# A change to a kernel

A Trainium2 kernel in raw Bass. Each change is traced through the code before it is run; then its result is given, and at the end why.

## The inputs

From the reference program:

~~~python
kernel_name = 'mk_macaron_d1_jaxref_r4_12f82f'
_drawn_inputs = setup_inputs
def setup_inputs(seed: int=0):
    np.random.seed(seed)
    _w = jnp.asarray
    def _L0_attn_setup():
        import jax, jax.numpy as jnp
        import numpy as np
        import math
        B, T, E, H = (4, 512, 256, 16)
        D = E // H
        rng = jax.random.key(seed)
        k1, k2, k3, k4, k5 = jax.random.split(rng, 5)
        scale_w = 1.0 / math.sqrt(E)
        return {'query': jax.random.normal(k1, (B, T, E), jnp.float32), 'key': jax.random.normal(k2, (B, T, E), jnp.float32), 'value': jax.random.normal(k3, (B, T, E), jnp.float32), 'in_proj_weight': jax.random.normal(k4, (3 * E, E), jnp.float32) * scale_w, 'out_proj_weight': jax.random.normal(k5, (E, E), jnp.float32) * scale_w}
    _L0_attn_in = _L0_attn_setup()
    def _L0_ffn_setup():
        import jax, jax.numpy as jnp
        import numpy as np
        E = 8
        K = 2
        D = 256
        B, N = (4, 1024)
        DC = 128
        key = jax.random.key(seed)
        ks = jax.random.split(key, 6)
        x = jax.random.normal(ks[0], (B, N, D), jnp.float32)
        cond = jax.random.normal(ks[1], (B, N, DC), jnp.float32)
        mask = jnp.ones((B, N), jnp.float32)
        W_shared = jax.random.normal(ks[2], (D, D), jnp.float32) * 0.02
        W_expert = jax.random.normal(ks[3], (D, D), jnp.float32) * 0.02
        W_gate = jax.random.normal(ks[4], (D, E - 1), jnp.float32) * 0.02
        bias = jnp.zeros((D,), jnp.float32)
        return dict(x=x, cond=cond, mask=mask, W_shared=W_shared, W_expert=W_expert, W_gate=W_gate, bias=bias)
    _L0_ffn_in = _L0_ffn_setup()
    _d = {'L0_attn_query': _L0_attn_in['query'], 'L0_attn_key': _L0_attn_in['key'], 'L0_attn_value': _L0_attn_in['value'], 'L0_attn_in_proj_weight': _L0_attn_in['in_proj_weight'], 'L0_attn_out_proj_weight': _L0_attn_in['out_proj_weight'], 'L0_ffn_cond': _L0_ffn_in['cond'], 'L0_ffn_mask': _L0_ffn_in['mask'], 'L0_ffn_W_shared': _L0_ffn_in['W_shared'], 'L0_ffn_W_expert': _L0_ffn_in['W_expert'], 'L0_ffn_W_gate': _L0_ffn_in['W_gate'], 'L0_ffn_bias': _L0_ffn_in['bias']}
    _x0 = _d['L0_attn_query']
    _d['L0_attn_query'] = jax.random.normal(jax.random.fold_in(jax.random.key(seed), 1), (8, 1024, 256), dtype=_x0.dtype)
    del _x0
    return _d
def setup_inputs(seed=0):
    import zlib
    import numpy as np
    out = dict(_drawn_inputs(seed))
    spreads = {'L0_ffn_bias': (0.0, 0.1)}
    factors = {}
    for name, (base, spread) in spreads.items():
        noise = np.random.default_rng([zlib.crc32(name.encode()), seed]).standard_normal(out[name].shape)
        drawn = base * np.exp(spread * noise) if base else spread * noise
        out[name] = jnp.asarray(drawn.astype(out[name].dtype))
    for name, factor in factors.items():
        out[name] = (out[name] * factor).astype(out[name].dtype)
    return out
~~~

## The kernel

This version passes the check below. Parts that the changes do not touch are left out, as marked.

~~~python
from contextlib import ExitStack
import concourse.bass as bass
from concourse import mybir
F32 = mybir.dt.float32
F32R = mybir.dt.float32r
BF16 = mybir.dt.bfloat16
ALU = mybir.AluOpType
ACT = mybir.ActivationFunctionType
AX = mybir.AxisListType
P = 128
B, T, E = 8, 1024, 256
H, D = 16, 16
NEXP = 7
EPS = 1e-5
CHUNK = 512
TPC = CHUNK // P
NCHUNK = B * T // CHUNK
KC = E // P
GH = 4
NG = B * H // GH
GPB = H // GH
KT = T // P
BANK = 512
YL = E + NEXP + 1
W_QK, W_V, W_SH, W_EX, W_OUT = 0, 2 * E, 3 * E, 4 * E, 4 * E + YL
WCOLS = W_OUT + E
W_FFN, W_QKV, W_PROJ = slice(W_SH, W_OUT), slice(W_QK, W_SH), slice(W_OUT, WCOLS)
HALF = P // 2
TERMS = ((0, 0), (0, 1), (1, 0))
# ... lines 30 to 55 stand in the diff
    [(7, 0, 512, 0)],
    [(6, 0, 512, 0)],
    [(5, 0, 512, 0)],
    [(4, 0, 512, 0)],
    [(2, 0, 384, 0), (0, 0, 128, 384)],
    [(6, 512, 384, 0), (4, 512, 128, 384)],
# ... lines 62 to 70 stand in the diff
    def sb(self, name, shape, dt=F32):
        return self.ctx.enter_context(self.nc.sbuf_tensor(name, shape, dt))
    def sem(self, name):
        return self.ctx.enter_context(self.nc.semaphore(name))
class Chain:
    def __init__(self, eng, sem, base):
        self.eng, self.sem, self.base, self.n = eng, sem, base, 0
    def __call__(self, ins):
        ins.then_inc(self.sem, 1)
        self.n += 1
        self.eng.wait_ge(self.sem, self.base + self.n)
class Hold:
    COLS = 8
    def __init__(self, ar):
        self.dve_out = ar.sb("hold_dve", [P, self.COLS])
        self.pool_out = ar.sb("hold_pool", [P, self.COLS])
    def dve(self, dve, col):
        dve.memset(self.dve_out[:, col:col + 1], 0.0)
    def pool(self, pool, col, zero):
        pool.tensor_tensor(self.pool_out[:, col:col + 1], zero[:, 0:1], zero[:, 1:2], ALU.add)
def project(pe, out, lh, ll, rh, rl):
    terms = [(a[ch], b[ch]) for ch in range(KC) for a, b in ((lh, rh), (lh, rl), (ll, rh))]
    for n, (a, b) in enumerate(terms):
        last = pe.matmul(out, a, b, start=(n == 0), stop=(n == len(terms) - 1))
    return last
def pairs(eng, lo, hi, step):
    if (hi - lo) % 2:
        step(lo)
        lo += 1
    with loop(eng, 0, (hi - lo) // 2) as r:
        for k in range(2):
            step(r * 2 + (lo + k))
def turns(eng, lo, hi, step):
    if (hi - lo) % 2:
        step(lo, lo % 2)
        lo += 1
    with loop(eng, 0, (hi - lo) // 2) as r:
        for k in range(2):
            step(r * 2 + (lo + k), (lo + k) % 2)
def loop(eng, lo, hi):
    return eng.bass.Fori(lo, hi, engines=(eng.engine,), hint_back_edge=True)
GATE_LINKS = 10
class Ffn:
    def __init__(self, ar, name, w, banks, zero, col=0):
        self.w, self.banks, self.hold = w, banks, ar.hold
        sb, sem = (lambda n, s, d=F32: ar.sb(f"{name}_{n}", s, d)), (lambda n: ar.sem(f"{name}_{n}"))
        self.stats = sb("stats", [P, TPC, 6])
        self.mv = sb("mv", [P, TPC, 2])
        self.veps = sb("veps", [P, TPC])
        self.nmean = sb("nmean", [P, TPC])
        self.zero, self.col = zero, col
        self.rstd = sb("rstd", [P, TPC])
        self.nbias = sb("nbias", [P, TPC])
        self.xn = sb("xn", [P, TPC, E])
        self.xh = sb("xh", [P, KC, CHUNK], F32R)
        self.xl = sb("xl", [P, KC, CHUNK], F32R)
        self.bn_done = sem("bn_done")
        self.mv_ready = sem("mv_ready")
        self.pool_chain = sem("pool_chain")
        self.xn_ready = sem("xn_ready")
        self.t_ready = sem("t_ready")
        self.xh_ready = sem("xh_ready")
        self.xl_ready = sem("xl_ready")
    def dve_stats(self, dve, k, t, x):
        dve.bn_stats(self.stats[:, t, :], x[:, t, :]).then_inc(self.bn_done, 1)
    def dve_aggregate(self, dve, k, first=False):
        dve.wait_ge(self.bn_done, k * TPC + TPC)
        if not first:
            dve.wait_ge(self.xn_ready, k * TPC)
        self.hold.dve(dve, self.col)
        for t in range(TPC):
            dve.bn_aggr(self.mv[:, t, :], self.stats[:, t, :]).then_inc(self.mv_ready, 1)
    def pool_rstd(self, pool, k, mhalf, first=False):
        ch = Chain(pool, self.pool_chain, k * 4)
        pool.wait_ge(self.mv_ready, k * TPC + TPC)
        if not first:
            pool.wait_ge(self.xn_ready, k * TPC)
        pool.tensor_tensor(self.nmean[:], self.zero[:], self.mv[:, :, 0], ALU.subtract).then_inc(self.pool_chain, 1)
        ch.n += 1
        ch(pool.tensor_scalar(self.veps[:], self.mv[:, :, 1], EPS, None, ALU.add))
        ch(pool.tensor_tensor(self.rstd[:], self.veps[:], mhalf[:], ALU.pow))
        pool.tensor_tensor(self.nbias[:], self.nmean[:], self.rstd[:], ALU.mult).then_inc(self.pool_chain, 1)
    def act_normalise(self, act, k, x, first=False, tiles=range(TPC)):
# ... lines 154 to 160 left out
    def pe_transpose(self, pe, k, ident, src=None):
        src = self.xn if src is None else src
        for ch in range(KC):
            for t in range(TPC):
                if ch == 0:
                    pe.wait_ge(self.xn_ready, k * TPC + t + 1)
                last = pe.transpose(self.banks["T"][ch][:, t * P:(t + 1) * P],
                                    src[:, t, ch * P:(ch + 1) * P], ident[:])
            last.then_inc(self.t_ready, 1)
    def act_high(self, act, k):
        for ch in range(KC):
            act.wait_ge(self.t_ready, k * KC + ch + 1)
            act.copy(self.xh[:, ch, :], self.banks["T"][ch][:]).then_inc(self.xh_ready, 1)
# ... lines 174 to 183 left out
class Experts:
    def __init__(self, ar, name, w, banks, ln, turns=1):
        self.w, self.banks, self.ln, self.turns = w, banks, ln, turns
        sb, sem = (lambda n, s, d=F32: ar.sb(f"{name}_{n}", s, d)), (lambda n: ar.sem(f"{name}_{n}"))
# ... lines 188 to 220 left out
    def act_tile(self, act, k, t, first=False, turn=0):
# ... lines 222 to 225 left out
    def dve_tile(self, dve, k, t, turn=0):
        dve.wait_ge(self.ffn_ready, k * TPC + t + 1)
        dve.wait_ge(self.xb_ready, k * TPC + t + 1)
        dve.scalar_tensor_tensor(out=self.acc[turn][:, t, :], in0=self.banks["F"][t % 2][0][:, 0:E], scalar=0.5,
                                 in1=self.xb[:, t, :], op0=ALU.mult, op1=ALU.add).then_inc(self.acc_ready, 1)
# ... lines 231 to 236 left out
    def dve_gate(self, dve, k):
# ... lines 238 to 241 left out
        for t in range(TPC):
            last = dve.max(self.top[:, t, :], self.ex[:, t, :])
            if t < TPC - 1:
                last.then_inc(self.gate_chain, 1)
                ch.n += 1
        ch(last)
        ch(dve.tensor_tensor(self.den[:], self.top[:, :, 0], self.top[:, :, 1], ALU.add))
        ch(dve.reciprocal(self.rden[:], self.den[:]))
        ch(dve.tensor_tensor(self.w2[:], self.top[:, :, 0:2], self.rden[:].unsqueeze(2).to_broadcast([P, TPC, 2]), ALU.mult))
        ch(dve.tensor_tensor(self.wsum[:], self.w2[:, :, 0], self.w2[:, :, 1], ALU.add))
        assert ch.n == GATE_LINKS
    def act_exp(self, act, k):
        act.wait_ge(self.gate_chain, k * GATE_LINKS + 2)
        act.activation(self.ex[:, :, 0:NEXP], self.dl[:], ACT.Exp, scale=2.0).then_inc(self.ex_ready, 1)
    def dve_out(self, dve, k, t, out, turn=0):
        if t == 0:
            dve.wait_ge(self.acc_ready, k * TPC + TPC)
        dve.scalar_tensor_tensor(out=out[:, t, :], in0=self.yl[turn][:, t, 0:E], scalar=self.wsum[:, t:t + 1],
                                 in1=self.acc[turn][:, t, :], op0=ALU.mult, op1=ALU.add).then_inc(self.out_ready, 1)
    def pool_xb(self, pool, k, x, hbias, first=False):
        for t in range(TPC):
            if not first:
                pool.wait_ge(self.acc_ready, k * TPC - TPC + t + 1)
            pool.tensor_tensor(self.xb[:, t, :], x[:, t, :], hbias[:], ALU.add).then_inc(self.xb_ready, 1)
# ... lines 266 to 268 left out
class Ahead:
    GROUPS = 2
    STACK = 16 * 2 * 2 * len(TERMS)
    def __init__(self, ar):
        self.qs = [ar.sb(f"qs{n}", [P, PAIRS, T], F32R) for n in range(self.GROUPS)]
        self.ks = [ar.sb(f"ks{n}", [P, PAIRS, T], F32R) for n in range(self.GROUPS)]
        self.mask = ar.sb("mask", [P, BANK])
        self.stacked = [ar.sem(f"stacked{n}") for n in range(NBUF)]
        self.ready = ar.sem("mask_ready")
    def load(self, sp, scratch, i, qs, ks, sem):
        b, gg = i // GPB, i % GPB
        for n, parts in enumerate(TERMS):
            for kind, dst in ((0, qs), (1, ks)):
                src = scratch["qk_b"][bass.ds(b, 1), kind, parts[kind], bass.ds(gg, 1)].rearrange(
                    "a o (g s) d n -> s (a o d) g n", s=2)
                for half in range(2):
                    row = half * HALF + n * D
                    sp.dma_start(dst[row:row + D, :, :].bitcast(F32), src[half]).then_inc(sem, 16)
    def pool_mask(self, pool):
        chain = Chain(pool, self.ready, 0)
        chain(pool.memset(self.mask[:], 0.0))
        diag = self.mask[:, BANK - P:BANK]
        chain(pool.affine_select(out=diag, in_=diag, compare_op=ALU.is_ge, fill=MASKED, base=0,
                                 pattern=[[-1, P]], channel_multiplier=1))
class First:
# ... lines 294 to 302 left out
    def load_num(self, sp, scratch, c):
        for ch in range(KC):
            heads = bass.ds(c // 2 * H + ch * (H // KC), H // KC)
            sp.dma_start(self.num[:, ch, :], scratch["o_rows"][heads, 0:D, bass.ds(c % 2, 1)].rearrange(
                "h d f n -> h d (f n)")).then_inc(self.o_loaded, 16)
    def load_rden(self, sp, scratch, c):
        for ch in range(KC):
            heads = bass.ds(c // 2 * H + ch * (H // KC), H // KC)
            sp.dma_start(self.rden[:, ch, :], scratch["r"][heads, bass.ds(c % 2 * CHUNK, CHUNK)].unsqueeze(1).to_broadcast(
                [H // KC, D, CHUNK])).then_inc(self.o_loaded, 16)
    def load_x1(self, sp, scratch, c):
        sp.dma_start(self.x1[:], scratch["x1"][bass.ds(c, 1)].rearrange("a p t e -> p (a t) e")).then_inc(self.x1_loaded, 16)
def stage_a(nc, psum, const, io, scratch, ahead):
    ident, mhalf, zero, hbias, wh, wl, hold = const
    with ExitStack() as ctx:
        ar = Arena(nc, ctx, hold)
        banks = {"T": psum[0:2], "F": [psum[2:4], psum[4:6]], "Q": psum[6:8]}
# ... lines 320 to 349 left out
        def _(sp):
            def load_weights(names, sem):
                for name in names:
                    src, col = io["weights"][name]
                    n = src.shape[1]
                    sp.dma_start(stage[:, :, col:col + n], src.rearrange("(k p) n -> p k n", p=P)).then_inc(sem, 16)
# ... lines 356 to 386 left out
            for g in range(ahead.GROUPS):
                c = NCHUNK - 1 - ahead.GROUPS + g
                step(c, True, c < NCHUNK - 2)
                ahead.load(sp, scratch, g, ahead.qs[g], ahead.ks[g], ahead.stacked[g])
# ... lines 391 to 421 left out
        def _(act):
            act.preload_act_table(ACT.Exp)
            def high_weights(cols):
                act.copy(wh[:, :, cols], stage[:, :, cols]).then_inc(wh_ready, 1)
# ... lines 426 to 431 left out
            def high(c, j, first):
                kind, i = PROJ[j]
                act.wait_ge(qkv_ready, c * QKV + j + 1)
                if kind == "v":
                    if not first:
                        act.wait_ge(v_stored, c * 16)
                    act.copy(v[:, 2 * i:2 * i + 2, :], proj_bank[j][:].rearrange("p (t e) -> p t e", t=2)).then_inc(qh_ready, 1)
# ... lines 439 to 525 left out
                    low(c - 1, 1)
                if nxt:
                    ln1.dve_low(dve, c + 1)
                if prev:
                    low(c - 1, 2)
                    low(c - 1, 3)
            dve.wait_ge(x_loaded, 16)
            for t in range(TPC):
                ln1.dve_stats(dve, 0, t, x)
            ln1.dve_aggregate(dve, 0, first=True)
            low_weights(W_FFN, 1)
            dve.wait_ge(brow_loaded, 16)
            dve.tensor_scalar(hbias[:], brow[:], 0.5, None, ALU.mult).then_inc(b_ready, 1)
            ln1.dve_low(dve, 0)
            step(FIRST, False, True)
            low_weights(W_QKV, 2)
            low_weights(W_PROJ, 3)
            with loop(dve, 1, NCHUNK - 1) as c:
                step(c, True, True)
            step(NCHUNK - 1, True, False)
            ln2.dve_low(dve, NCHUNK - 1)
            for i in range(NQK):
                low(NCHUNK - 1, i)
        @block.tensor
        def _(pe):
            def qkv(c, js, first=False, last=False):
                th, tl = ln2.whole()
                for j in js:
                    kind, i = PROJ[j]
                    if j == 0:
                        pe.wait_ge(ln2.xl_ready, c * KC + KC)
                        if first:
                            pe.wait_ge(wl_ready, 3)
                    if last:
                        pe.wait_ge(ql_ready, c * NQK)
                        pe.wait_ge(qh_ready, c * QKV)
                    elif j in (0, 2):
                        pe.wait_ge(ffn.yl_ready, c * TPC + TPC + 3 + j // 2)
                        pe.wait_ge(ffn.acc_ready, c * TPC + TPC + 3 + j // 2)
                    elif j == 4 and not first:
                        pe.wait_ge(ql_ready, c * NQK)
                    bank = proj_bank[j]
                    if kind == "qk":
                        cols = slice(W_QK + i * P, W_QK + (i + 1) * P)
                        project(pe, bank[:], [wh[:, ch, cols] for ch in range(KC)], [wl[:, ch, cols] for ch in range(KC)],
                                th, tl).then_inc(qkv_ready, 1)
                    else:
                        cols = slice(W_V, W_V + E)
                        for t in (2 * i, 2 * i + 1):
                            lh, ll = ln2.tile(t)
                            done = project(pe, bank[:, (t % 2) * E:(t % 2 + 1) * E], lh, ll,
                                           [wh[:, ch, cols] for ch in range(KC)], [wl[:, ch, cols] for ch in range(KC)])
                        done.then_inc(qkv_ready, 1)
            def step(c, prev, nxt, prev_first=False):
                if prev and not prev_first:
                    pe.wait_ge(ql_ready, c * NQK - 2 * NQK + 2)
                ffn.pe_tile(pe, c, 0)
                if prev and not prev_first:
                    pe.wait_ge(qh_ready, c * QKV - 2 * QKV + 4)
                ffn.pe_tile(pe, c, 1)
                ffn.pe_tile(pe, c, 2)
                if prev:
                    ln2.pe_transpose(pe, c - 1, ident)
                ffn.pe_tile(pe, c, 3)
                if prev:
                    qkv(c - 1, range(PROJ_EARLY), prev_first)
                if nxt:
                    ln1.pe_transpose(pe, c + 1, ident)
                if prev:
                    qkv(c - 1, range(PROJ_EARLY, QKV), prev_first)
            pe.wait_ge(c_ready, 5)
            ln1.pe_transpose(pe, 0, ident)
            pe.wait_ge(wl_ready, 1)
            step(FIRST, False, True)
            step(1, True, True, True)
            pairs(pe, 2, NCHUNK - 1, lambda c: step(c, True, True))
            step(NCHUNK - 1, True, False)
            ln2.pe_transpose(pe, NCHUNK - 1, ident)
            qkv(NCHUNK - 1, range(QKV), last=True)
def stage_b(nc, psum, const, scratch, ahead, chunk):
# ... lines 606 to 612 stand in the diff
        ones = ar.sb("b_ones", [2, PAIRS, T])
# ... lines 614 to 622 stand in the diff
        den = ar.sb("b_den", [EARLY, T])
        z_ready = ar.sem("b_z_ready")
        ones_ready = ar.sem("b_ones_ready")
        ones_placed = ar.sem("b_ones_placed")
        v_loaded = ar.sem("b_v_loaded")
        vx_ready = ar.sem("b_vx_ready")
        m_tile = ar.sem("b_m_tile")
        m_read = ar.sem("b_m_read")
        m_chain = ar.sem("b_m_chain")
        m_turned = ar.sem("b_m_turned")
        m_out = ar.sem("b_m_out")
        m_placed = [ar.sem(f"b_m_placed{n}") for n in range(NBUF)]
        s_tile = ar.sem("b_s_tile")
        p_ready = ar.sem("b_p_ready")
        p_masked = ar.sem("b_p_masked")
        pv_done = ar.sem("b_pv_done")
        o_out = ar.sem("b_o_out")
        o_stored = [ar.sem(f"b_o_stored{n}") for n in range(2)]
        den_loaded = ar.sem("b_den_loaded")
        r_ready = ar.sem("b_r_ready")
        r_stored = ar.sem("b_r_stored")
        ND = len(DIAG_SLOTS)
        class Group:
            def __init__(self, r, k):
                if isinstance(r, int):
                    r, k = 0, NBUF * r + k
                self.r, self.k, self.buf = r, k, k % NBUF
            def at(self, per, more=0):
                return self.r * (NBUF * per) + (self.k * per + more)
            def turn(self, per, more=0):
                return self.r * per + (self.k // NBUF * per + more)
            def next(self, n):
                return Group(self.r, self.k + n) if not isinstance(self.r, int) else Group(0, self.k + n)
# ... lines 656 to 663 stand in the diff
            return slice(h % 2 * HALF, h % 2 * HALF + n)
        def groups(eng, step):
            step(Group(0, 0), False)
            with loop(eng, 0, (NG - 2) // NBUF) as r:
                for k in range(1, NBUF + 1):
                    step(Group(r, k), False)
            step(Group(0, NG - 1), True)
        assert (NG - 2) % NBUF == 0
        block = ctx.enter_context(nc.Block())
        @block.sync
        def _(sp):
            def load(g):
                ahead.load(sp, scratch, g.at(1) % NG, qs[g.buf], ks[g.buf], stacked[g.buf])
            def load_v(g):
                i = g.at(1)
                b, gg = i // GPB, i % GPB
                sp.dma_start(vin[:], scratch["v_b"][bass.ds(b, 1), :, :, bass.ds(gg, 1)].rearrange(
                    "a k p g n -> p (a k) (g n)")).then_inc(v_loaded, 16)
            def place_ones():
                sp.wait_ge(ones_ready, 1)
                for n in range(NBUF):
                    for half in (0, HALF):
                        sp.dma_start(ks[n][half + SROWS:half + SROWS_M, :, :].bitcast(F32),
                                     ones[:]).then_inc(ones_placed, 16)
            def place_m(g):
                sp.wait_ge(m_out, g.at(1, 1))
                for n, half in enumerate((0, HALF)):
                    sp.dma_start(qs[g.buf][half + SROWS:half + SROWS_M, :, :].rearrange(
                        "r g (i p) -> r (g i) p", p=P).bitcast(F32),
                        mt[n * GH * KT:(n + 1) * GH * KT, :].bitcast(F32)).then_inc(m_placed[g.buf], 16)
            def store(g, half):
                sp.wait_ge(o_out, g.at(2, half + 1))
                sp.dma_start(scratch["o"][bass.ds(g.at(1), 1), :, half].rearrange("a r n -> (a r) n"),
                             o[:, half, :]).then_inc(o_stored[half], 16)
            load_v(Group(0, 0))
            place_ones()
            place_m(Group(0, 0))
            def step(g, last):
                if not last:
                    if not g.first:
                        sp.wait_ge(s_tile, g.at(TILES))
                    load(g.next(2))
                    sp.wait_ge(vx_ready, g.at(1, 1))
                    load_v(g.next(1))
                if last:
                    for half in range(2):
                        sp.wait_ge(o_stored[half], 16 * (NG - GPB))
                    sp.dma_start(den[:], scratch["o_rows"][0:EARLY, D].rearrange("r f n -> r (f n)")).then_inc(den_loaded, 16)
                    chunk.load_num(sp, scratch, 0)
                    chunk.load_x1(sp, scratch, 0)
                if not g.first:
                    store(g.next(-1), 1)
                if last:
                    sp.wait_ge(r_ready, 1)
                    sp.dma_start(scratch["r"][0:EARLY, :], den[:]).then_inc(r_stored, 16)
                else:
                    place_m(g.next(1))
                store(g, 0)
            groups(sp, step)
            sp.wait_ge(r_stored, 16)
            chunk.load_rden(sp, scratch, 0)
            store(Group(0, NG - 1), 1)
            for half in range(2):
                sp.wait_ge(o_stored[half], 16 * NG)
        @block.gpsimd
        def _(pool):
            filled = Chain(pool, ones_ready, 0)
            filled(pool.memset(ones[:], 1.0))
            for n in range(NBUF):
                filled(pool.memset(vx[n][:], 1.0))
            def expand_v(g):
                pool.wait_ge(v_loaded, g.at(16, 16))
                hold.pool(pool, ND, zero)
                pool.tensor_copy(vx[g.buf][:, :, :, 0:D],
                                 vin[:].rearrange("p k (h d) -> p k h d", h=GH)).then_inc(vx_ready, 1)
            def step(g, last):
                for s in DIAG_SLOTS:
# ... lines 741 to 747 stand in the diff
                    if s == LOW_DONE and not last:
                        expand_v(g.next(1))
            expand_v(Group(0, 0))
            groups(pool, step)
        @block.scalar
        def _(act):
            def out_m(g):
                act.wait_ge(m_turned, g.at(1, 1))
# ... lines 756 to 783 stand in the diff
        @block.vector
        def _(dve):
            dve.memset(mparts[:].bitcast(F32), 0.0).then_inc(z_ready, 1)
# ... lines 787 to 802 stand in the diff
                ins.then_inc(m_read, 1)
            def part(g, n):
                if n == 0:
                    dve.wait_ge(m_read, g.at(TILES, TILES))
                    two = slice(KT // 2, KT)
                    dve.tensor_tensor(pm[:, g.buf, 0, :, two], pm[:, g.buf, 0, :, two], pm[:, g.buf, 1, :, two],
                                      ALU.max).then_inc(m_chain, 1)
                    return
                if n == 1 and not g.first:
                    dve.wait_ge(m_turned, g.at(1))
                dve.wait_ge(m_chain, g.at(3, n))
                whole = pm[:, g.buf, 0, :, :].rearrange("p (s g) i -> p s (g i)", s=2)
                if n == 1:
                    ins = dve.tensor_scalar(mparts[:, 0:2, 0, :], whole, -1.0, None, ALU.mult)
                else:
                    ins = dve.scalar_tensor_tensor(out=mparts[:, 0:2, 1, :], in0=whole, scalar=-1.0,
                                                   in1=mparts[:, 0:2, 0, :].bitcast(F32), op0=ALU.mult, op1=ALU.subtract)
                ins.then_inc(m_chain, 1)
            def next_maxima(g):
                for a in range(AHEAD):
                    for h in range(GH):
                        if a == 0 and h < 3:
                            part(g, h)
                        maximum(g.next(1), a, h)
            def step(g, last):
                if last:
                    dve.wait_ge(den_loaded, 16)
                    dve.reciprocal(den[:], den[:]).then_inc(r_ready, 1)
                    dve.wait_ge(chunk.o_loaded, chunk.LOADS)
                    for ch in range(KC):
                        dve.tensor_tensor(chunk.on[:, ch, :], chunk.num[:, ch, :], chunk.rden[:, ch, :],
                                          ALU.mult).then_inc(chunk.on_ready, 1)
                    return
                for a in range(AHEAD, NSLOT):
                    for h in range(GH):
                        maximum(g.next(1), a, h)
                next_maxima(g.next(1))
            for a in range(NSLOT):
                for h in range(GH):
                    maximum(Group(0, 0), a, h)
            next_maxima(Group(0, 0))
            groups(dve, step)
        @block.tensor
# ... lines 846 to 864 stand in the diff
                t, h = s * GH + n, S_ORDER[n]
                if t == 0:
# ... lines 867 to 881 stand in the diff
                pe.wait_ge(p_ready, g.at(TILES, GH * (s + 1)))
                if DIAG[s]:
# ... lines 884 to 915 stand in the diff
            for a in range(AHEAD):
                for h in range(GH):
                    max_tile(Group(0, 1), a, h)
                if a == 0:
                    turn_m(Group(0, 0))
            groups(pe, step)
            for s in (NSLOT - 2, NSLOT - 1):
                values(Group(0, NG - 1), s)
def stage_c(nc, psum, const, io, scratch, chunk):
    ident, mhalf, zero, hbias, wh, wl, hold = const
    with ExitStack() as ctx:
        ar = Arena(nc, ctx, hold)
        banks = {"T": psum[0:2], "F": [psum[2:4], psum[4:6]]}
        o_bank = psum[6:8]
        num, rden, on, x1, LOADS = chunk.num, chunk.rden, chunk.on, chunk.x1, chunk.LOADS
        o_loaded, x1_loaded, on_ready = chunk.o_loaded, chunk.x1_loaded, chunk.on_ready
        oh = ar.sb("c_oh", [P, KC, CHUNK], F32R)
        ol = ar.sb("c_ol", [P, KC, CHUNK], F32R)
        den = ar.sb("c_den", [P, T * H // P])
        x2 = ar.sb("c_x2", [P, TPC, E])
        out = ar.sb("c_out", [P, TPC, E])
        ln = Ffn(ar, "c_ln", (wh, wl), banks, zero)
        ffn = Experts(ar, "c_ffn", (wh, wl), banks, ln, turns=2)
        den_loaded = ar.sem("c_den_loaded")
        r_ready = ar.sem("c_r_ready")
        r_stored = ar.sem("c_r_stored")
        oh_ready = ar.sem("c_oh_ready")
        ol_ready = ar.sem("c_ol_ready")
        op_ready = ar.sem("c_op_ready")
        x2_ready = ar.sem("c_x2_ready")
        stored = ar.sem("c_stored")
        c_ready = ar.sem("c_c_ready")
        block = ctx.enter_context(nc.Block())
        @block.sync
        def _(sp):
            def load_o(c):
                chunk.load_num(sp, scratch, c)
                chunk.load_rden(sp, scratch, c)
            def store(c):
                sp.wait_ge(ffn.out_ready, c * TPC + TPC)
                sp.dma_start(io["out"][bass.ds(c, 1)].rearrange("a p t e -> p (a t) e"), out[:]).then_inc(stored, 16)
            def step(c, prev2, nxt, nxt2):
                if nxt:
                    sp.wait_ge(x2_ready, c * TPC + TPC)
                    chunk.load_x1(sp, scratch, c + 1)
                if nxt2:
                    sp.wait_ge(on_ready, c * KC + 2 * KC)
                    load_o(c + 2)
                if prev2:
                    store(c - 2)
            sp.dma_start(den[:], scratch["o_rows"][EARLY:B * H, D].rearrange("h f (q n) -> h (f q) n", n=T * H // P)).then_inc(den_loaded, 16)
            sp.wait_ge(on_ready, KC)
            load_o(1)
            step(0, False, True, True)
            sp.wait_ge(r_ready, 1)
            sp.dma_start(scratch["r"][EARLY:B * H, :].rearrange("h (q n) -> (h q) n", n=T * H // P), den[:]).then_inc(r_stored, 16)
            sp.wait_ge(r_stored, 16)
            step(1, False, True, True)
            with loop(sp, 2, NCHUNK - 2) as c:
                step(c, True, True, True)
            step(NCHUNK - 2, True, True, False)
            step(NCHUNK - 1, True, False, False)
            store(NCHUNK - 2)
            store(NCHUNK - 1)
            sp.wait_ge(stored, NCHUNK * 16)
        @block.gpsimd
        def _(pool):
            pool.memset(ffn.ex[:], 0.0).then_inc(c_ready, 1)
            def divide(c):
                pool.wait_ge(o_loaded, c * LOADS + LOADS)
                pool.wait_ge(ol_ready, c * KC)
                for ch in range(KC):
                    pool.tensor_tensor(on[:, ch, :], num[:, ch, :], rden[:, ch, :], ALU.mult).then_inc(on_ready, 1)
            def low(c):
                for ch in range(KC):
                    pool.wait_ge(oh_ready, c * KC + ch + 1)
                    pool.tensor_tensor(ol[:, ch, :], on[:, ch, :], oh[:, ch, :].bitcast(F32),
                                       ALU.subtract).then_inc(ol_ready, 1)
            def step(c, nxt, first=False):
                if nxt:
# ... lines 996 to 1004 left out
        def _(act):
            act.wait_ge(c_ready, 1)
            def high(c, first=False):
                if not first:
                    act.wait_ge(op_ready, c * TPC)
                for ch in range(KC):
                    act.wait_ge(on_ready, c * KC + ch + 1)
                    act.copy(oh[:, ch, :], on[:, ch, :]).then_inc(oh_ready, 1)
            def step(c, parity, prev2, prev, here, nxt):
                turn = 1 - parity
                k = FIRST if isinstance(c, int) and c == 1 else c - 1
                fresh = isinstance(c, int) and c < 3
# ... lines 1017 to 1043 left out
        def _(dve):
            def output(c, t, turn):
                if t == 0:
                    if not (isinstance(c, int) and c == 0):
                        dve.wait_ge(stored, c * 16)
                ffn.dve_out(dve, c, t, out, turn)
            def residual(c, tiles, later=True):
                for t in tiles:
# ... lines 1052 to 1057 left out
                    dve.tensor_tensor(x2[:, t, :], o_bank[t % 2][:, (t // 2) * E:(t // 2 + 1) * E], x1[:, t, :],
                                      ALU.add).then_inc(x2_ready, 1)
# ... lines 1060 to 1063 left out
            def step(c, parity, prev2, prev, here):
                turn = 1 - parity
                def collect(t):
                    if not (isinstance(c, int) and c < 3):
# ... lines 1068 to 1103 left out
        def _(pe):
            def project_out(c, later, tiles):
# ... lines 1106 to 1110 left out
                for t in tiles:
# ... lines 1112 to 1114 left out
                    project(pe, o_bank[t % 2][:, (t // 2) * E:(t // 2 + 1) * E],
# ... lines 1116 to 1133 left out
def macaron(nc, x, wqkv_t, wsh_t, wex_t, wgate, wout_t, bias, out):
# ... lines 1135 to 1137 left out
    scr_o = nc.dram_tensor("scr_o", [NG, P, 2, CHUNK], F32).ap()
    scr_r = nc.dram_tensor("scr_r", [B * H, T], F32).ap()
    scratch = {
        "qk": scr_qk,
        "qk_b": scr_qk.rearrange("b k q (g h d) f n -> b k q g h d (f n)", g=GPB, h=GH),
# ... lines 1143 to 1146 left out
        "o_rows": scr_o.rearrange("g (h r) f n -> (g h) r f n", h=GH),
# ... lines 1148 to 1156 left out
    with ExitStack() as ctx:
        ar = Arena(nc, ctx)
        psum = [ctx.enter_context(nc.psum_tensor(f"bank{n}", [P, BANK], F32)) for n in range(8)]
# ... lines 1160 to 1167 left out
        with ExitStack() as both:
            ahead = Ahead(Arena(nc, both))
            stage_a(nc, psum, const, io, scratch, ahead)
            stage_b(nc, psum, const, scratch, ahead, chunk)
        stage_c(nc, psum, const, io, scratch, chunk)
# ... lines 1173 to 1193 left out
~~~

## The check

Each version is built for the chip and then run in the instruction-level simulator with its race detector on. The run must end, and the outputs must be finite and agree with the reference within bounds. A version can fail by a data race, a semaphore race, a deadlock, NaN or inf, wrong values, a read of memory that it has not written, or a refusal by the build. The simulator fills memory that was never written with NaN and refuses most reads of bytes that still belong to an earlier tile.

## Change 1, to the kernel above

~~~diff
--- before.py
+++ after.py
@@ -30,26 +30,30 @@
 SROWS = len(TERMS) * D
 SROWS_M = SROWS + 2
 PAIRS = GH // 2
-S_ORDER, M_ORDER = (0, 2, 1, 3), (1, 3, 0, 2)
+S_ORDER, M_ORDER = (1, 3, 0, 2), (0, 2, 1, 3)
 NBUF = 3
 AHEAD = 3
 MASKED = -1.0e38
 SLOTS = [
     [(0, 0, 512, 0)],
+    [(1, 128, 384, 0), (3, 384, 128, 384)],
+    [(2, 256, 256, 0), (6, 768, 256, 256)],
     [(0, 512, 512, 0)],
-    [(1, 128, 384, 0), (7, 896, 128, 384)],
-    [(2, 256, 256, 0), (6, 768, 256, 256)],
-    [(3, 384, 128, 0), (5, 640, 384, 128)],
     [(1, 512, 512, 0)],
     [(2, 512, 512, 0)],
     [(3, 512, 512, 0)],
     [(4, 512, 512, 0)],
+    [(5, 640, 384, 0), (7, 896, 128, 384)],
 ]
 NSLOT = len(SLOTS)
 TILES = NSLOT * GH
 DIAG = [[off for j, q0, n, off in s if q0 == j * P] for s in SLOTS]
 DIAG_SLOTS = [s for s in range(NSLOT) if DIAG[s]]
-LOW_DONE, HIGH_DONE = 4, 8
+LOW_DONE, HIGH_DONE = 2, 8
+VALUE_PIECES = [[(s, *piece) for piece in SLOTS[s] if (s > LOW_DONE) == (piece[1] >= BANK)] for s in range(NSLOT)]
+VALUE_PIECES[LOW_DONE + 1] += [(LOW_DONE, *piece) for piece in SLOTS[LOW_DONE] if piece[1] >= BANK]
+PROB_BUF = [s % 3 for s in range(NSLOT)]
+PROB_BUF[LOW_DONE] = 3
 MAX_SLOTS = [
     [(3, 0, 512, 0)],
     [(7, 512, 512, 0)],
@@ -62,9 +66,9 @@
     [(1, 0, 256, 0), (5, 512, 256, 256)],
 ]
 EARLY = (B - 1) * H
-SB = 3
-M_BANK = 2
-TURN_NEXT = SB * (GH // SB) + M_BANK
+SB, MB = 3, 4
+TURN_SLOT = NSLOT - AHEAD
+TURN_TILE = TURN_SLOT * GH + GH - 1
 class Arena:
     def __init__(self, nc, ctx, hold=None):
         self.nc, self.ctx, self.hold = nc, ctx, hold
@@ -606,7 +610,7 @@
     ident, _, zero, *_, hold = const
     with ExitStack() as ctx:
         ar = Arena(nc, ctx, hold)
-        s_bank, m_bank, o_bank = psum[0:SB], psum[SB:2 * SB], psum[2 * SB:2 * SB + 2]
+        s_bank, m_bank, o_bank = psum[0:SB], psum[SB:SB + MB], psum[SB + MB]
         more = range(ahead.GROUPS, NBUF)
         qs = ahead.qs + [ar.sb(f"b_qs{n}", [P, PAIRS, T], F32R) for n in more]
         ks = ahead.ks + [ar.sb(f"b_ks{n}", [P, PAIRS, T], F32R) for n in more]
@@ -614,9 +618,9 @@
         mask, stacked, STACK = ahead.mask, ahead.stacked, ahead.STACK
         vx = [ar.sb(f"b_vx{n}", [P, KT, GH, 2 * D]) for n in range(NBUF)]
         vin = ar.sb("b_vin", [P, KT, GH * D])
-        probs = ar.sb("b_probs", [P, NBUF, GH, BANK])
+        probs = ar.sb("b_probs", [P, max(PROB_BUF) + 1, GH, BANK])
         o = ar.sb("b_o", [P, 2, BANK])
-        junk = ar.sb("b_junk", [P, SB, BANK], BF16)
+        junk = ar.sb("b_junk", [P, MB, BANK], BF16)
         pm = ar.sb("b_pm", [P, NBUF, 2, GH, KT])
         mparts = ar.sb("b_mparts", [P, P // (GH * KT), 2, PAIRS * KT], F32R)
         mt = ar.sb("b_mt", [2 * GH * KT, P], F32R)
@@ -656,8 +660,15 @@
             @property
             def first(self):
                 return isinstance(self.r, int) and self.k == 0
-        def score_bank(t, last):
-            return (s_bank + m_bank)[t % (2 * SB)] if last else s_bank[t % SB]
+        def ring(g, t):
+            return g.k * (TILES + 1) + t + (t >= TURN_TILE)
+        def score_bank(g, t, last):
+            if last:
+                n = t % (SB + MB)
+                return m_bank[n - SB] if n >= SB else s_bank[ring(g, n) % SB]
+            return s_bank[ring(g, t) % SB]
+        def turn_bank(g):
+            return s_bank[(ring(g, TURN_TILE) - 1) % SB]
         def place(h):
             return h % 2 * PAIRS + h // 2
         def rows(h, n):
@@ -741,7 +752,7 @@
                     pool.wait_ge(p_ready, g.at(TILES, GH * (s + 1)))
                     hold.pool(pool, DIAG_SLOTS.index(s), zero)
                     for n, off in enumerate(DIAG[s]):
-                        blk = probs[:, s % NBUF, :, off:off + P]
+                        blk = probs[:, PROB_BUF[s], :, off:off + P]
                         ins = pool.affine_select(out=blk, in_=blk, compare_op=ALU.is_ge, fill=0.0, base=0,
                                                  pattern=[[0, GH], [1, P]], channel_multiplier=-1)
                     ins.then_inc(p_masked, 1)
@@ -756,28 +767,30 @@
                 if not g.first:
                     p = g.next(-1)
                     act.wait_ge(m_placed[p.buf], p.turn(32, 32))
-                act.copy(mt[:], m_bank[M_BANK][0:2 * GH * KT, 0:P]).then_inc(m_out, 1)
+                bank = turn_bank(g.next(-1)) if g.k or not isinstance(g.r, int) else s_bank[SB - 1]
+                act.copy(mt[:], bank[0:2 * GH * KT, 0:P]).then_inc(m_out, 1)
             def out_o(g, half):
                 act.wait_ge(pv_done, g.at(NSLOT, (LOW_DONE, HIGH_DONE)[half] + 1))
                 if not g.first:
                     act.wait_ge(o_stored[half], g.at(16))
-                act.copy(o[:, half, :], o_bank[half][:]).then_inc(o_out, 1)
+                act.copy(o[:, half, :], o_bank[:]).then_inc(o_out, 1)
             def exp(g, s, last):
                 if not (g.first and s < NBUF):
                     act.wait_ge(pv_done, g.at(NSLOT, s - NBUF + 1))
                 for n, h in enumerate(S_ORDER):
+                    if n == GH - 1:
+                        if s == 1 and not g.first:
+                            out_o(g.next(-1), 1)
+                        if s == LOW_DONE + 2:
+                            out_o(g, 0)
+                        if s == TURN_SLOT and not last:
+                            out_m(g.next(1))
                     t = s * GH + n
                     act.wait_ge(s_tile, g.at(TILES, t + 1))
-                    act.activation(probs[:, s % NBUF, h, :], score_bank(t, last)[:], ACT.Exp).then_inc(p_ready, 1)
+                    act.activation(probs[:, PROB_BUF[s], h, :], score_bank(g, t, last)[:], ACT.Exp).then_inc(p_ready, 1)
             def step(g, last):
                 for s in range(NSLOT):
                     exp(g, s, last)
-                    if s == 2 and not g.first:
-                        out_o(g.next(-1), 1)
-                    if s == NSLOT - AHEAD and not last:
-                        out_m(g.next(1))
-                    if s == LOW_DONE + 3:
-                        out_o(g, 0)
             out_m(Group(0, 0))
             groups(act, step)
             out_o(Group(0, NG - 1), 1)
@@ -787,16 +800,16 @@
             dve.wait_ge(z_ready, 1)
             def maximum(g, a, n):
                 t, h = a * GH + n, M_ORDER[n]
-                bank = m_bank[t % SB]
+                bank = m_bank[t % MB]
                 pieces = [(i, bank[:, off:off + w], w, off, k0 + w == (i + 1) * P) for i, k0, w, off in MAX_SLOTS[a]]
                 dve.wait_ge(m_tile, g.at(TILES, t + 1))
                 if any(diagonal for *_, diagonal in pieces):
-                    if not (g.first and t < SB):
-                        dve.wait_ge(m_read, g.at(TILES, t - SB + 1))
+                    if not (g.first and t < MB):
+                        dve.wait_ge(m_read, g.at(TILES, t - MB + 1))
                     hold.dve(dve, t % 4)
                 for i, src, w, off, diagonal in pieces:
                     if diagonal:
-                        ins = dve.tensor_tensor_reduce(junk[:, t % SB, off:off + w], src, mask[:, BANK - w:BANK], 1.0, 0.0, ALU.add,
+                        ins = dve.tensor_tensor_reduce(junk[:, t % MB, off:off + w], src, mask[:, BANK - w:BANK], 1.0, 0.0, ALU.add,
                                                        ALU.max, pm[:, g.buf, 0, place(h), i:i + 1])
                     else:
                         ins = dve.tensor_reduce(pm[:, g.buf, 1, place(h), i:i + 1], src, AX.X, ALU.max)
@@ -846,19 +859,22 @@
         def _(pe):
             def turn_m(g):
                 pe.wait_ge(m_chain, g.at(3, 3))
-                pe.wait_ge(m_read, g.at(TILES, TILES + M_BANK + 1))
-                pe.transpose(m_bank[M_BANK][:, 0:P],
+                if g.k or not isinstance(g.r, int):
+                    p = g.next(-1)
+                    pe.wait_ge(p_ready, p.at(TILES, TURN_TILE - SB + 1))
+                    bank = turn_bank(p)
+                else:
+                    bank = s_bank[SB - 1]
+                pe.transpose(bank[:, 0:P],
                              mparts[:].rearrange("p q r n -> p (q r n)").bitcast(F32), ident[:]).then_inc(m_turned, 1)
             def max_tile(g, a, n):
                 t, h = a * GH + n, M_ORDER[n]
                 if t == 0:
                     pe.wait_ge(stacked[g.buf], g.turn(STACK, STACK))
-                if not (g.first and t < SB):
-                    pe.wait_ge(m_read, g.at(TILES, t - SB + 1))
-                if t == TURN_NEXT and not g.first:
-                    pe.wait_ge(m_out, g.at(1))
+                if not (g.first and t < MB):
+                    pe.wait_ge(m_read, g.at(TILES, t - MB + 1))
                 for i, k0, w, off in MAX_SLOTS[a]:
-                    last = pe.matmul(m_bank[t % SB][:, off:off + w], qs[g.buf][rows(h, SROWS), h // 2, i * P:(i + 1) * P],
+                    last = pe.matmul(m_bank[t % MB][:, off:off + w], qs[g.buf][rows(h, SROWS), h // 2, i * P:(i + 1) * P],
                                      ks[g.buf][rows(h, SROWS), h // 2, k0:k0 + w], start=True, stop=True)
                 last.then_inc(m_tile, 1)
             def score_tile(g, s, n, last):
@@ -867,15 +883,20 @@
                     if g.first:
                         pe.wait_ge(ones_placed, 16 * 2 * NBUF)
                     pe.wait_ge(m_placed[g.buf], g.turn(32, 32))
-                if last and t == SB:
-                    pe.wait_ge(m_read, NG * TILES + AHEAD * GH)
-                elif last and t > SB:
-                    if t >= 2 * SB:
-                        pe.wait_ge(p_ready, g.at(TILES, t - 2 * SB + 1))
+                if last and t >= SB:
+                    if t == SB:
+                        pe.wait_ge(m_read, NG * TILES + AHEAD * GH)
+                    if t >= SB + MB:
+                        pe.wait_ge(p_ready, g.at(TILES, t - SB - MB + 1))
+                elif not last and TURN_TILE <= t < TURN_TILE + SB:
+                    if t == TURN_TILE + SB - 1:
+                        pe.wait_ge(m_out, g.at(1, 2))
+                    else:
+                        pe.wait_ge(p_ready, g.at(TILES, t - SB + 2))
                 elif not (g.first and t < SB):
                     pe.wait_ge(p_ready, g.at(TILES, t - SB + 1))
                 for j, q0, w, off in SLOTS[s]:
-                    done = pe.matmul(score_bank(t, last)[:, off:off + w], ks[g.buf][rows(h, SROWS_M), h // 2, j * P:(j + 1) * P],
+                    done = pe.matmul(score_bank(g, t, last)[:, off:off + w], ks[g.buf][rows(h, SROWS_M), h // 2, j * P:(j + 1) * P],
                                      qs[g.buf][rows(h, SROWS_M), h // 2, q0:q0 + w], start=True, stop=True)
                 done.then_inc(s_tile, 1)
             def values(g, s):
@@ -884,32 +905,44 @@
                     pe.wait_ge(p_masked, g.at(ND, DIAG_SLOTS.index(s) + 1))
                 if s == 0:
                     pe.wait_ge(vx_ready, g.at(1, 1))
-                if s < 2 and not g.first:
-                    pe.wait_ge(o_out, g.at(2, s - 1))
-                for j, q0, n, off in SLOTS[s]:
-                    half, col = q0 // BANK, q0 % BANK
+                    if not g.first:
+                        pe.wait_ge(o_out, g.at(2))
+                if s == LOW_DONE + 1:
+                    pe.wait_ge(o_out, g.at(2, 1))
+                pieces = VALUE_PIECES[s]
+                for n, (src, j, q0, w, off) in enumerate(pieces):
+                    col = q0 % BANK
                     for h in range(GH):
-                        last = pe.matmul(o_bank[half][2 * D * h:2 * D * (h + 1), col:col + n], vx[g.buf][:, j, h, :],
-                                         probs[:, s % NBUF, h, off:off + n], start=(j == 0),
-                                         stop=(s in (LOW_DONE, HIGH_DONE) and half == (s == HIGH_DONE)),
+                        last = pe.matmul(o_bank[2 * D * h:2 * D * (h + 1), col:col + w], vx[g.buf][:, j, h, :],
+                                         probs[:, PROB_BUF[src], h, off:off + w], start=(j == 0),
+                                         stop=(s in (LOW_DONE, HIGH_DONE) and n == len(pieces) - 1),
                                          tile_position=(0, 2 * D * h))
                 last.then_inc(pv_done, 1)
+            def event(g, s):
+                if s >= 2:
+                    values(g, s - 2)
+                elif not g.first:
+                    values(g.next(-1), NSLOT - 2 + s)
             def step(g, last):
+                def maxima(s, n):
+                    if not last:
+                        a = s + AHEAD
+                        if a < NSLOT:
+                            max_tile(g.next(1), a, n)
+                        else:
+                            max_tile(g.next(2), a - NSLOT, n)
                 for s in range(NSLOT):
-                    for h in range(GH):
-                        score_tile(g, s, h, last)
-                        if s == NSLOT - AHEAD + 1 and h == 0 and not last:
-                            turn_m(g.next(1))
-                        if not last:
-                            a = s + AHEAD
-                            if a < NSLOT:
-                                max_tile(g.next(1), a, h)
-                            else:
-                                max_tile(g.next(2), a - NSLOT, h)
-                    if s >= 2:
-                        values(g, s - 2)
-                    elif not g.first:
-                        values(g.next(-1), NSLOT - 2 + s)
+                    score_tile(g, s, 0, last)
+                    maxima(s, 0)
+                    score_tile(g, s, 1, last)
+                    maxima(s, 1)
+                    maxima(s, 2)
+                    score_tile(g, s, 2, last)
+                    event(g, s)
+                    if s == TURN_SLOT and not last:
+                        turn_m(g.next(1))
+                    maxima(s, 3)
+                    score_tile(g, s, 3, last)
             for a in range(NSLOT):
                 for h in range(GH):
                     max_tile(Group(0, 0), a, h)
~~~

### Trace

1. The hunks in order.
   - Constants: `S_ORDER` and `M_ORDER` swap. `SLOTS` is reordered, `LOW_DONE` goes from 4 to 2, and `VALUE_PIECES` and `PROB_BUF` are new.
   - `MB=4`, `TURN_SLOT=6`, `TURN_TILE=27`; `M_BANK` and `TURN_NEXT` go.
   - PSUM: `s_bank` is banks 0-2, `m_bank` is 3-6, `o_bank` is the single bank 7.
   - SBUF: `probs` grows to 4 buffers and `junk` to 4.
   - `ring` and `turn_bank` are new, and `score_bank` now also takes `g`.
   - Pool: the mask uses `PROB_BUF`.
   - ACT: `out_m` reads a score bank; `out_o` reads the one `o_bank`; both move inside `exp` before its fourth tile.
   - DVE: `SB` becomes `MB`.
   - PE: `turn_m`, `max_tile`, `score_tile`, `values` and the step order change.

2. Tables. There are nine slots, so TILES=36, and each slot fills 512 columns. Low keys: j0 0-512, j1 128-512, j2 256-512, j3 384-512. High keys: j0 to j4 512-1024, j5 640, j6 768, j7 896. The causal area is complete. DIAG_SLOTS=[0,1,2,7,8] and ND=5, so hold column 5 is inside `COLS = 8`. Slot 2 is in DIAG_SLOTS, so `expand_v` is still called each group. VALUE_PIECES[2] is only (2,2,256,256,0); VALUE_PIECES[3] is (3,0,512,512,0) and then (2,6,768,256,256).

3. Space. `probs` goes from 24 to 32 KiB and `junk` from 3 to 4 KiB. Visible stage B tensors: qs and ks 48, mask 2, ones 8, vx 12, vin 2, probs 32, o 4, junk 4, den 4, small ones 2, weights about 25, chunk tensors about 16. That is near 160 KiB of about 208, so it fits.

4. Does the score ring name one bank per live tile? `ring` gives 37 positions per group; tile 26 is position 26, the turn is 27, tile 27 is 28, tile 35 is 36. Three groups make 111, divisible by 3, so ignoring `r` is sound (group 4 is r=1,k=1; 148-37=111).
   - Tile 0 of group g reuses the bank of the previous tile 33 and waits p_ready 36g-2, the count after that tile.
   - The turn reuses tile 24's bank and waits `TURN_TILE - SB + 1` = 25.
   - Tile 27 follows tile 25 and waits 26; tile 28 follows tile 26 and waits 27.
   - Tile 29 follows the turn and waits m_out g+2. `out_m(Group(0,0))` gives 1 and step g's `out_m(g.next(1))` gives g+2.
   - Tile 30 follows tile 27 and waits 28.

   All counts are exact.

5. The first turn has no bank wait. It writes `s_bank[2]`, and score tile 2 of group 0 writes the same bank. Tile 0 waits `m_placed`, whose DMA waits m_out 1, so the ACT read is over.

6. Last group, k=31. Tiles 0-2 stay on the ring. Tiles 3-6 take banks 3-6; tile 3 waits m_read 32*36+12, which is all that DVE ever produces (step 30 reads group 32's twelve tiles). Tile 7 waits p_ready 1 for tile 0's bank. `exp` calls the same `score_bank`. No turn is made here.

7. Max ring. 36 is a multiple of 4, so t%4 continues across groups. PE waits m_read t-3, the count after tile t-4. DVE writes `junk[t%4]` after the same count. The hold column t%4 was last written before tile t-4's counted instruction, which the wait covers. The removed m_out wait at `TURN_NEXT` protected a turn in an m bank; no turn goes there now. `mparts` still has the m_turned wait, and `mt` the m_placed wait.

8. Can the single `o_bank` mix halves? values(g,2) raises pv_done to 9g+3, and `out_o(g,0)` waits exactly that. values(g,3) waits o_out 2g+1 before its j=0 start. `out_o(g,1)` waits 9g+9, and values(g+1,0) waits o_out 2g+2. In slot 3 the j=0 piece with start covers all 512 columns before the j=6 piece accumulates. The Trainium skill's PSUM page says such a start clears the bits of the written quadrants in that bank; each head has its own quadrant, so heads do not disturb one another. At slot 8 stop marks only the last 128-wide piece. The same page says last_mm behaves as 0, and every column is already accumulated.

9. Prob buffers by slot: 0,1,3,0,1,2,0,1,2. `exp` of slot s waits until values(s-3) has finished. Slot 3 overwrites slot 0; slot 4, slot 1; slot 6, slot 3; slot 7, slot 4; slot 8, slot 5; slot 5 overwrites the previous slot 8. Buffer 3 is read late, by values(g,3), and rewritten by exp(g+1,2), which needs values(g,8). Slot 2's mask precedes values(g,2) by p_masked 5g+3, so the later read by values(g,3) is covered too.

10. Does the earlier `expand_v(g+1)` overwrite vx still in use? It follows p_ready 36g+12, while the buffer's last reader is values(g-2,8) in PE step g-1. Score tiles of g come later on PE, where matmuls complete in program order, so that read is over. The load into vin depends on s_tile 36g and vx_ready g+1, both already reached.

11. Deadlock search.
   - ACT before tile 7 waits for values(g-1,8). PE issues that after score 6, which needs p_ready 36g+4; ACT has done 7 tiles.
   - ACT before tile 19 waits for values(g,2), issued after score 18.
   - values(g,3) follows score 22, whose p_ready 20 already lies past `out_o(g,0)` in ACT order.
   - ACT before tile 27 waits m_turned g+2; the turn follows score 26 and values(g,4), needs p_ready 25, and ACT has passed 27 tiles.
   - The turn's m_chain needs DVE `part(g+1,2)`, which comes after maxima n=0,1 of group g+2, slot 0. PE issues n=0,1,2 before the turn. `part(g+1,1)` needs only the previous turn.
   - exp of slot s needs values(s-3), issued before the last score of slot s-1.
   - SP: place_m(g+1) follows store(g-1,1), whose o_out 2g is reached in slot 1; `out_o` needs only stores from earlier SP positions.

   No cycle appears.

12. Row halves. Score and max heads use rows 0 or 64, so adjacent matmuls may overlap in the array. The same page forbids different row tiles in one bank at once. Each bank reuse waits for a reader (p_ready, m_read or m_out), and pieces within one tile use one head's rows.

13. Order lists. PE and ACT share `S_ORDER`, PE and DVE share `M_ORDER`, and PE's new step still emits n=0,1,2,3 in each stream, so counts match tiles. Some DVE lines are left out of the print, but the changed ones are shown whole.

14. Weighing. No step left a fault. The riskiest access is the transpose into a score bank in the middle of the ring, closed on one side by `pe.wait_ge(p_ready, p.at(TILES, TURN_TILE - SB + 1))` and on the other by `pe.wait_ge(m_out, g.at(1, 2))`. The forecast is that the version passes.

Verdict before the run: it passes the check (chance of passing: 89 in 100).

### Result

The version passed the check. It also gave the right result on a Trainium2 chip.

## Why change 1 passed

A near version failed with a data race:

~~~text
PsumBankConflict: PSUM bank conflict (core 0): PE WRITE(bank3) and the earlier DVE READ(bank3) both use PSUM bank 3, partitions 0-31, and nothing orders them: the earlier instruction is DVE instruction #4046 and engine PE is only synchronized with DVE instructions through #4045.
Prior Instruction I-6061 : DVE TensorReduce wait:S[b_m_tile]>=R[DVE_tmp_6058] out=[dt.float32@b_pm_set+167:[[192, 128], [1, 1]]] in=[dt.float32@bank3_set:[[512, 128], [1, 512]]] op=AluOpType.max axis=AxisListType.X  update:S[b_m_read]++1
[cut]
~~~

From that version to this one:

~~~diff
--- before.py
+++ after.py
@@ -886,5 +886,5 @@
                 if last and t >= SB:
                     if t == SB:
-                        pe.wait_ge(m_read, NG * TILES)
+                        pe.wait_ge(m_read, NG * TILES + AHEAD * GH)
                     if t >= SB + MB:
                         pe.wait_ge(p_ready, g.at(TILES, t - SB - MB + 1))
~~~

The fragile place is the last group, where score tiles leave the three score banks and enter the maxima's banks 3-6. PE and DVE process maxima for one group past the end: 32 * 36 tiles, then 3 * 4 more, 1164 in all. Tile 3 takes bank 3, and `pe.wait_ge(m_read, NG * TILES + AHEAD * GH)` waits for all 1164 reads.

The near version waited for `NG * TILES`, 1152. That adds nothing: PE's own last `max_tile` (group 32, t=11) had already waited for 32*36 + 11 - 4 + 1 = 1160. Reads 1161 to 1164, one for each of banks 3-6, stayed unordered. Bank 3's is t=8, the 1161st.

The message fits that tile. Its TensorReduce spans 512 columns and writes `pm` element 167: buffer 2 (128), second half (32), place 0, i=7. That is group 32 (32 % 3 = 2), head 0, slot 2 `[(7, 0, 512, 0)]`. PE is synchronized through #4045 and the read is #4046. The printed part of the message names no PE instruction, but by the code the first PE write to bank 3 after that tile's matmul is score tile 3 of the last group.

The deciding rule, that PE and DVE may not touch one bank and quadrant unordered, stands in the message and in the Trainium skill's PSUM page. The count comes from the code.

The trace in hindsight. The forecast was right. Step 6 decided it: it set tile 3 in bank 3 against "m_read 32*36+12, which is all that DVE ever produces", exactly the count the near version lacked. It did not note that PE's earlier waits reach only 1160. Steps 4, 8, 9 and 11 recount correctly for the score ring, the single output bank, the four probability buffers and the wait order. The result bears out the deadlock search of step 11 and the claim of step 3 that the tensors fit, though not its sum. Nothing printed shows whether the simulator checks step 12's row-tile question; the separate chip run gave right values. Step 13 notes left-out DVE lines, but no conclusion depended on them.

To carry over. When a final iteration borrows banks from a stream that runs ahead, count every read that stream makes, those past the last real group included, and compare the wait both with that total and with what the engine's earlier waits already guarantee.
